# A change to a kernel

A Trainium2 kernel in raw Bass. Each change is traced through the code before it is run; then its result is given, and at the end why.

## The inputs

From the reference program:

~~~python
kernel_name = 'mk_xattn_ffn_d2_seqx_r4_b95a49'
~~~

The reference program's inputs, by name, type and shape:

~~~text
x: float32 [4, 512, 512]
ctx_512: float32 [4, 512, 128]
mask_SxS2_bk1: bool [512, 512]
mask_BxS2_bf0: bool [4, 512]
L0_xattn_Wq: float32 [128, 128]
L0_xattn_bq: float32 [128]
L0_xattn_Wk: float32 [128, 128]
L0_xattn_bk: float32 [128]
L0_ffn_w_gate: float32 [1408, 512]
L0_ffn_w_up: float32 [1408, 512]
L0_ffn_w_down: float32 [512, 1408]
L0_ffn_up_reorder_index: int32 [512]
L0_ffn_down_reorder_index: int32 [1408]
L1_xattn_Wq: float32 [2048, 512]
L1_xattn_w_kc_q: float32 [16, 128, 384]
L1_xattn_w_kc_kv: float32 [16, 128, 128]
L1_xattn_W_qr: float32 [16, 384, 64]
L1_xattn_W_kr: float32 [16, 128, 64]
L1_xattn_Wo: float32 [512, 2048]
L1_ffn_Wr: float32 [32, 512]
L1_ffn_U: float32 [32, 512, 16]
L1_ffn_V: float32 [32, 16, 512]
L1_ffn_attr: float32 [32, 32]
L1_ffn_Wa: float32 [1, 32]
~~~

## The kernel

This version passes the check below. Parts that the changes do not touch are left out, as marked.

~~~python
from contextlib import ExitStack
import numpy as np
import concourse.bass as bass
from concourse import mybir
P = 128
B, S, D = 4, 512, 512
T = B * S
NT = T // P
TPB = S // P
KC = D // P
DC = 128
FF = 1408
FC = FF // P
H = 16
HP = H // 2
R = 64
CQ = 384
QC = CQ // P
NP_ = B * HP
# ... lines 20 to 26 stand in the diff
U32 = mybir.dt.uint32
I32 = mybir.dt.int32
# ... lines 29 to 31 left out
AX_X = mybir.AxisListType.X
HEAD_WEIGHTS = (("cqT", QC * P), ("wqr", QC * R), ("wq", D), ("wkv", DC), ("woT", D))
HEAD_WIDTH = sum(width for _, width in HEAD_WEIGHTS)
MID_WIDTH = sum(width for _, width in HEAD_WEIGHTS[:3])
def ring(ctx, nc):
    def sb(name, shape, dt=F32):
        return ctx.enter_context(nc.sbuf_tensor(name, shape, dt))
    def ps(name, shape, dt=F32):
        return ctx.enter_context(nc.psum_tensor(name, shape, dt))
    def sem(name):
        return ctx.enter_context(nc.semaphore(name))
    return sb, ps, sem
# ... lines 44 to 49 left out
def after(eng, sem, value):
    if not isinstance(value, int) or value > 0:
        eng.wait_ge(sem, value)
# ... lines 53 to 56 left out
def stage_masked_attention(nc, sem, d, x_res, mean, rstd, ident, tok, w_in):
    with ExitStack() as ctx:
        sb, ps, _ = ring(ctx, nc)
        ctxT = sb("a_ctxT", [P, T])
        wT = sb("a_wT", [P, 2, P])
# ... lines 62 to 70 stand in the diff
        m_half = sb("a_mhalf", [P, NT])
        qT = sb("a_qT", [P, S])
        kT = sb("a_kT", [P, B, S])
# ... lines 74 to 76 left out
        xn = sb("a_xn", [P, 2, S])
        z = sb("a_z", [P, 2, S])
        prob = sb("a_prob", [P, 2, S])
        nmax = sb("a_nmax", [P, 2])
        rsum = sb("a_rsum", [P, 2])
        rinv = sb("a_rinv", [P, 2])
# ... lines 83 to 88 stand in the diff
        halves = sem("a_halves")
# ... lines 90 to 96 stand in the diff
        q_ready = sem("a_q_ready")
# ... lines 98 to 104 stand in the diff
        x_done = sem("a_x_done")
        shifts = sem("a_shifts")
        tok_means = sem("a_tok_means")
        tok_squares = sem("a_tok_squares")
        id_zero = sem("a_id_zero")
        SCALE = float(DC) ** -0.5
        block = ctx.enter_context(nc.Block())
        @block.sync
        def _(sp):
# ... lines 114 to 119 left out
            for b in range(B):
                sp.dma_start(x_res[:, TPB * b:TPB * (b + 1), :], x_rows[:, TPB * b:TPB * (b + 1), :]).then_inc(x_loaded[b], 16)
                if b == 0:
                    sp.dma_start(mask8[:], d["attn_mask"].rearrange("(t p) l -> p t l", p=P)).then_inc(m_loaded, 16)
                    sp.dma_start(pad8[:], d["pad_mask"].rearrange("(o b) l -> o b l", o=1).broadcast_to([P, B, S])).then_inc(m_loaded, 16)
            sp.dma_start(w_in["idx"][:], d["down_idx"].rearrange("(c p) -> p c", p=P), allow_slow_non_contiguous=True).then_inc(w_in["idx_loaded"], 16)
            sp.dma_start(w_in["raw_d"][:], d["L0_ffn_w_down"].rearrange("(c p) k -> p c k", p=P)).then_inc(w_in["down_loaded"], 16)
        @block.gpsimd
        def _(pool):
            pool.memset(ident[:], 0.0).then_inc(id_zero, 1)
            pool.memset(m_half[:], -0.5).then_inc(halves, 1)
            pool.wait_ge(id_zero, 1)
            pool.affine_select(out=ident[:], in_=ident[:], compare_op=ALU.not_equal, fill=1.0, base=0,
                               pattern=[[-1, P]], channel_multiplier=1).then_inc(id_zero, 1)
            pool.wait_ge(halves, 1)
            for b in range(B):
                tiles = slice(TPB * b, TPB * (b + 1))
                pool.wait_ge(stats_done, (2 * TPB + 2) * (b + 1))
# ... lines 138 to 147 stand in the diff
                pool.tensor_scalar(tok["neg_mean"][:, tiles], tok["sum"][:, tiles], -1.0 / D, 0.0, ALU.mult, ALU.add).then_inc(tok_means, 1)
# ... lines 149 to 156 stand in the diff
                        pool.indirect_dma_start(w_in["raw"][:, row, :], None, d[w],
                                                bass.IndirectOffsetOnAxis(ap=w_in["idx"][:, c:c + 1], axis=0)).then_inc(w_in["gathered"], 16)
                if n % TPB == 2:
                    token_means(n // TPB - 1)
            token_means(B - 1)
        @block.tensor
        def _(pe):
# ... lines 164 to 169 stand in the diff
                    n = b * TPB + t
                    if t == 0:
                        pe.wait_ge(k_ready, b + 1)
                    after(pe, z_scaled, n - 1)
# ... lines 174 to 184 stand in the diff
        def _(act):
            def keep_queries(b):
                act.wait_ge(q_mm, b + 1)
                after(act, score_mm, b * TPB)
                act.activation(qT[:], ps_q[:], ACT.Identity, bias=bias_qk[:, 0:1]).then_inc(q_ready, 1)
# ... lines 190 to 196 stand in the diff
            for b in range(B):
                act.wait_ge(k_mm, b + 1)
                act.activation(kT[:, b, :], ps_k[:, b % 2, :], ACT.Identity, bias=bias_qk[:, 1:2]).then_inc(k_ready, 1)
# ... lines 200 to 205 stand in the diff
                act.activation(xn[:, n % 2, :], x_res[:, n, :], ACT.Identity, bias=shift[:, n:n + 1], scale=rstd[:, n:n + 1]).then_inc(xn_done, 1)
            def square(n):
                act.wait_ge(tok_means, n // TPB + 1)
                after(act, tok_squares, n)
                act.activation(unread[:], x_res[:, n, :], ACT.Square, bias=tok["neg_mean"][:, n:n + 1], accum_out=tok["sq"][:, n:n + 1]).then_inc(tok_squares, 1)
# ... lines 211 to 221 left out
        def _(dve):
            def statistics(b):
                first = (2 * TPB + 2) * b
# ... lines 225 to 230 left out
                dve.wait_ge(stats_done, first + 2 * TPB)
                tiles = slice(TPB * b, TPB * (b + 1))
                dve.tensor_scalar(var_eps[:, tiles], mv[:, tiles, 1], LN_EPS, None, ALU.add).then_inc(stats_done, 1)
                dve.tensor_scalar(neg_mean[:, tiles], mv[:, tiles, 0], -1.0, None, ALU.mult).then_inc(stats_done, 1)
            def update(n, s):
# ... lines 236 to 238 left out
                dve.scalar_tensor_tensor(x_res[:, n, :], prob[:, s, :], rinv[:, s:s + 1], x_res[:, n, :],
                                         ALU.mult, ALU.add, accum_out=tok["sum"][:, n:n + 1]).then_inc(x_done, 1)
            def tile(n, t, b):
                s = t % 2
# ... lines 243 to 254 stand in the diff
                statistics(b)
            for n in range(NT):
# ... lines 257 to 262 left out
def stage_quantize(nc, sem, d, scr, x_res, rstd, tok, w_guT, w_dT, scale_rows, ident_b, qT, out_scale, w_in):
    N = 2 * FC
    with ExitStack() as ctx:
        sb, ps, _ = ring(ctx, nc)
        raw, raw_d, gathered, down_loaded = w_in["raw"], w_in["raw_d"], w_in["gathered"], w_in["down_loaded"]
        top = sb("w_top", [P, N + KC])
        scale = sb("w_scale", [P, N + KC])
# ... lines 270 to 278 stand in the diff
        m_half = sb("w_mhalf", [P, NT])
        tok_top = sb("w_toktop", [P, NT])
# ... lines 281 to 295 stand in the diff
        squared = sem("w_squared")
        var_done = sem("w_var_done")
# ... lines 298 to 300 left out
        scales = sem("w_scales")
        scaleT_mm = sem("w_scaleT_mm")
        scaleT_done = sem("w_scaleT_done")
# ... lines 304 to 308 left out
        scaled = sem("w_scaled")
        shifted = sem("w_shifted")
# ... lines 311 to 318 stand in the diff
        a_hi = sem("w_a_hi")
        a_lo = sem("w_a_lo")
        a_stored = sem("w_a_stored")
        b_mm = sem("w_b_mm")
        b_hi = sem("w_b_hi")
        b_lo = sem("w_b_lo")
# ... lines 325 to 344 stand in the diff
            return (kind["seen"] + c) % 2
        def keeps(done, h):
# ... lines 347 to 354 stand in the diff
            ins.then_inc(kept[keeper(kind, c)], 1)
        block = ctx.enter_context(nc.Block())
# ... lines 357 to 373 stand in the diff
                    sp.wait_ge(a_lo, k // 2 + 1)
                    sp.dma_start(scr["a"][k // 2], a_parts[:].rearrange("p a c h r -> p (a c h r)").bitcast(F32)).then_inc(a_stored, 16)
                if k == H - 4:
                    sp.wait_ge(scaleT_done, 1)
                    sp.dma_start(scale_dram, scaleT[:]).then_inc(scale_stored, 16)
                if k == H - 3:
                    sp.wait_ge(scale_stored, 16)
                    sp.dma_start(scale_rows[:], scale_dram.rearrange("(o c) p -> o (c p)", o=1).broadcast_to([P, (N + KC) * P])).then_inc(rows_loaded, 16)
            sp.wait_ge(rows_loaded, 16)
            sp.wait_ge(b_stored, 16 * H)
            sp.wait_ge(a_stored, 16 * HP)
        @block.gpsimd
        def _(pool):
# ... lines 387 to 393 left out
            for n in range(NT):
                pool.wait_ge(scaled, n + 1)
                pool.tensor_scalar(raw[:, n, :], x_res[:, n, :], neg_mean[:, n:n + 1], 1.0, ALU.add, ALU.mult).then_inc(centred, 1)
            pool.wait_ge(halves, 1)
            pool.wait_ge(var_done, 1)
            pool.tensor_tensor(rstd[:], var_eps[:], m_half[:], ALU.pow).then_inc(rstd_done, 1)
        @block.scalar
        def _(act):
            def scale_chunk(kind, c):
                if kind is WEIGHTS:
                    act.wait_ge(scales, 3 + 3 * sum(c >= first for first, _ in TOPS[1:]))
                    src, by, at = raw[:, c, :], inv, c
# ... lines 406 to 412 stand in the diff
            def square(n):
                after(act, squared, n - (NT - SQUARE_LAG))
# ... lines 415 to 439 stand in the diff
            for kind in KINDS:
                if kind is TOKENS:
                    act.wait_ge(tok_scales, 3)
                if kind is DOWN:
                    act.wait_ge(scales, 12)
                scale_chunk(kind, 0)
                for c in range(kind["chunks"] + LAG + 1):
                    if has(kind, c + 1):
# ... lines 448 to 454 stand in the diff
                        act.wait_ge(turned, kind["seen"] + k + 1)
                        keep_chunk(kind, k, lambda out, src: act.activation(out, src, ACT.Copy))
# ... lines 457 to 499 stand in the diff
            def make_scales(rows, g):
                dve.wait_ge(maxima, g + 1)
                dve.tensor_scalar(scale[:, rows], top[:, rows], 1.0 / FP8_MAX, None, ALU.mult).then_inc(scales, 1)
                dve.wait_ge(scales, 3 * g + 1)
                dve.reciprocal(inv[:, 0, rows], scale[:, rows]).then_inc(scales, 1)
                dve.wait_ge(scales, 3 * g + 2)
                dve.tensor_scalar(inv[:, 1, rows], inv[:, 0, rows], ROUNDER, None, ALU.mult).then_inc(scales, 1)
            def weight_tops(g):
                first, last = TOPS[g]
                dve.tensor_reduce(top[:, first:last], raw[:, first:last, :], AX_X, ALU.max, apply_absolute_value=True).then_inc(maxima, 1)
                make_scales(slice(first, last), g)
            def down_tops():
                dve.wait_ge(down_loaded, 16)
                dve.tensor_reduce(top[:, N:], raw_d[:], AX_X, ALU.max, apply_absolute_value=True).then_inc(maxima, 1)
                make_scales(slice(N, N + KC), 3)
            def token_tops(h):
                tiles = slice(h * NT // 2, (h + 1) * NT // 2)
                dve.wait_ge(centred, (h + 1) * NT // 2)
# ... lines 518 to 531 stand in the diff
            def shift_chunk(kind, c):
                cols = columns(kind, c)
                dve.wait_ge(scaled, kind["seen"] + c + 1)
                dve.wait_ge(sized, kind["seen"] + c + 1)
                dve.scalar_tensor_tensor(v[:, cols], big[:, cols], SUBNORMAL_ROUNDER, v[:, cols], ALU.max, ALU.add).then_inc(shifted, 1)
            def round_chunk(kind, c):
                cols = columns(kind, c)
                dve.wait_ge(shifted, kind["seen"] + c + 1)
                behind(dve, turned, kind, c)
                dve.scalar_tensor_tensor(q[:, cols], big[:, cols], SUBNORMAL_ROUNDER, v[:, cols], ALU.max, ALU.subtract).then_inc(rounded, 1)
# ... lines 542 to 575 left out
def stage_quantized_gated(nc, sem, d, x_res, w_guT, w_dT, scale_rows, ident_b, qT, out_scale, x_out, x_stored, load_next):
    with ExitStack() as ctx:
        sb, ps, _ = ring(ctx, nc)
        gate = sb("g_gate", [P, 3, FF])
        up = sb("g_up", [P, 2, FF])
        big = sb("g_big", [P, 2, FF], BF16)
# ... lines 582 to 588 left out
        ps_t = ps("g_pst", [P, 1024], BF16)
# ... lines 590 to 738 left out
        "raw_d": sb("w_rawd", [P, KC, FF]),
# ... lines 740 to 749 left out
def head_buffers(sb, sem):
    return {
        "kv": sb("p_kv", [P, NT, DC]),
        "cos": sb("p_cos", [P, TPB, DC]),
        "sin": sb("p_sin", [P, TPB, DC]),
# ... lines 755 to 757 left out
def load_heads(sp, d, h_in):
# ... lines 759 to 765 stand in the diff
        rot = sb("p_rot", [P, TPB, DC])
        kvs = sb("p_kvs", [P, 2, TPB, DC], F32R)
        kvTs = sb("p_kvTs", [P, 2, S], F32R)
        kr_raw = sb("p_krraw", [P, HP, P])
        kr = sb("p_kr", [P, HP, 2, P], F32R)
        xn = sb("p_xn", [P, 2, D])
# ... lines 772 to 776 left out
        ps_t = ps("p_pst", [P, 2, 512])
# ... lines 778 to 800 left out
        def _(sp):
            xT_dram = scr["xT"].rearrange("b p (c a t n) -> b t p c a n", c=KC, a=2, t=TPB)
            sp.dma_start(kr_raw[:], d["kr_pairs"].rearrange("h p n -> p h n")).then_inc(kr_loaded, 16)
            for n in range(NT):
# ... lines 805 to 807 left out
                if n % TPB == 2:
                    b = n // TPB
                    sp.wait_ge(kv_lo, b + 1)
                    sp.dma_start(scr["kv"][b], kvs[:].rearrange("p a t c -> p (a t c)").bitcast(F32)).then_inc(kv_stored, 16)
                    sp.wait_ge(kvT_lo, b + 1)
                    sp.dma_start(scr["kvT"][b], kvTs[:].rearrange("p a l -> p (a l)").bitcast(F32)).then_inc(kvT_stored, 16)
# ... lines 814 to 820 stand in the diff
            sp.wait_ge(kr_stored, 16)
# ... lines 822 to 824 left out
        def _(pool):
            pool.memset(m_half[:], -0.5).then_inc(halves, 1)
            pool.wait_ge(kv_loaded, 48)
            for b in range(B):
                rows = kv[:, TPB * b:TPB * (b + 1), :]
                after(pool, rope_done, 4 * b)
                pool.tensor_tensor(rot[:, :, :DC // 2], rows[:, :, DC // 2:], sin[:, :, :DC // 2], ALU.mult).then_inc(rope_done, 1)
                pool.tensor_tensor(rot[:, :, DC // 2:], rows[:, :, :DC // 2], sin[:, :, DC // 2:], ALU.mult).then_inc(rope_done, 1)
# ... lines 833 to 874 left out
        def _(dve):
            def statistics(b):
                first = (2 * TPB + 2) * b
# ... lines 878 to 894 left out
            for n in range(NT + 1):
                if n < NT:
                    normalize(n)
                if n >= 1:
                    m = n - 1
                    dve.wait_ge(x_hi, m + 1)
                    dve.tensor_tensor(xT[:, m % 4, :, 1, :], ps_t[:, m % 2, :].rearrange("p (c n) -> p c n", n=P),
                                      xT[:, m % 4, :, 0, :].bitcast(F32), ALU.subtract).then_inc(x_lo, 1)
                    if m % TPB == 2:
                        b = m // TPB
                        dve.wait_ge(kv_hi, b + 1)
                        dve.tensor_tensor(kvs[:, 1], kv[:, TPB * b:TPB * (b + 1), :], kvs[:, 0].bitcast(F32), ALU.subtract).then_inc(kv_lo, 1)
                        dve.wait_ge(kvT_hi, b + 1)
                        dve.tensor_tensor(kvTs[:, 1, :], ps_k[:], kvTs[:, 0, :].bitcast(F32), ALU.subtract).then_inc(kvT_lo, 1)
                    if m == TPB:
                        dve.wait_ge(kr_hi, 1)
# ... lines 911 to 922 stand in the diff
        kvT = sb("l_kvT", [P, 2, S], F32R)
        kv = sb("l_kv", [P, 2, TPB, DC], F32R)
        q_st = sb("l_qst", [P, 2, 2, S], F32R)
        k_pair = sb("l_kpair", [P, 2, S], F32R)
        k_st = sb("l_kst", [P, 2, 2, 2, S], F32R)
        prob = sb("l_prob", [P, 4, S])
        pT = sb("l_pT", [P, 2, 2, TPB, S], F32R)
        cT = sb("l_cT", [P, HEADS, 2, S], F32R)
        acc = sb("l_acc", [P, TPB, D])
        nmax = sb("l_nmax", [P, 4])
        rsum = sb("l_rsum", [P, 4])
        rinv = sb("l_rinv", [P, 4])
        ps_s = ps("l_pss", [P, 2, S])
        ps_p = ps("l_psp", [P, 2, S])
        ps_qk = ps("l_psqk", [P, S])
        ps_c = ps("l_psc", [P, 2, S])
        ps_o = ps("l_pso", [P, D])
        w_loaded = [sem(f"l_w_loaded{s}") for s in range(2)]
        xT_loaded = [sem(f"l_xT_loaded{c}") for c in range(KC)]
# ... lines 942 to 947 stand in the diff
        k_mm = sem("l_k_mm")
# ... lines 949 to 954 left out
        max_done = sem("l_max_done")
# ... lines 956 to 997 left out
        block = ctx.enter_context(nc.Block())
        @block.sync
        def _(sp):
            def load_pair(slot, h):
                sp.dma_start(flat(a_w[:, slot]), one(scr["a"], h)).then_inc(w_loaded[slot], 16)
# ... lines 1003 to 1008 stand in the diff
                    for half in range(2):
                        sp.dma_start(k_st[half * R:(half + 1) * R, slot, h].rearrange("p a n -> p (a n)").bitcast(F32),
                                     k_pair[h * R:(h + 1) * R].rearrange("p a n -> p (a n)").bitcast(F32)).then_inc(k_moved[slot], 16)
            def load_tokens(b):
                for c in range(KC):
                    sp.dma_start(flat(xT[:, c]), one(scr["xT"], b)[:, c * 2 * S:(c + 1) * 2 * S]).then_inc(xT_loaded[c], 16)
            def load_keys(b):
                sp.dma_start(flat(kvT), one(scr["kvT"], b)).then_inc(kvT_loaded, 16)
            x2 = scr["x2"].rearrange("(b t p) c -> b t p c", b=B, p=P)
            x3 = x_out.rearrange("(b t p) c -> b t p c", b=B, p=P)
# ... lines 1019 to 1027 left out
            def batch(b, first=False, last=False):
                for p in range(HP):
                    g = HP * b + p
                    if not (first and p == 0):
                        move_keys(g, p % 2)
                    if p == HP - 1 and not last:
                        sp.wait_ge(k_mm, HP * (b + 1))
                        load_keys(b + 1)
# ... lines 1036 to 1041 stand in the diff
                    if not first and p == 1:
                        for c in range(TPB):
                            sp.wait_ge(pv_mm, TPB * H * b - (TPB - 1 - c))
                            load_values(b, c)
                    if not first and p in (2, 3):
                        for t in (2 * p - 4, 2 * p - 3):
                            swap(b, t)
            def swap(b, t):
                sp.wait_ge(added, (4 * b - 1) * TPB + t + 1)
                sp.dma_start(one(x3, b - 1)[t], acc[:, t, :]).then_inc(acc_stored[t], 16)
# ... lines 1052 to 1070 left out
        def _(pe):
# ... lines 1072 to 1086 left out
            def unit(n, j):
# ... lines 1088 to 1106 left out
                if (at := lagged(n, j, PV_LAG)) is not None:
                    c = at % 4
                    g = HEADS * n + at // 4
                    slot = (at // 4) % 2
# ... lines 1111 to 1119 left out
                if (at := out_step(n, j)) is not None:
# ... lines 1121 to 1129 left out
                    for k, x, y in products[4 * (step - 1):4 * step] if step else ():
                        slot = (QUAD * quad + k) % HEADS
# ... lines 1132 to 1136 left out
                if (np := next_pair(n, j)) is not None:
                    p, slot = np
# ... lines 1139 to 1195 left out
        def _(dve):
# ... lines 1197 to 1212 left out
            def unit(n, j):
# ... lines 1214 to 1219 left out
                if (at := lagged(n, j, TURN_LAG)) is not None:
                    dve.wait_ge(pT_hi, u - TURN_LAG + 1)
                    slot, cols = (at // 4) % 2, slice((at % 4) * P, (at % 4 + 1) * P)
                    dve.tensor_tensor(pT[:, slot, 1, :, cols], ps_p[:, at % 2, :].rearrange("p (c n) -> p c n", n=P),
                                      pT[:, slot, 0, :, cols].bitcast(F32), ALU.subtract).then_inc(pT_lo, 1)
                if j % 4 == 2 and (at := lagged(n, j, PV_LAG + 4)) is not None:
                    g = HEADS * n + at // 4
                    dve.wait_ge(c_hi, g + 1)
                    slot = (at // 4) % HEADS
# ... lines 1229 to 1245 left out
def stage_routed_experts(nc, sem, d, x_in, out, ident):
    with ExitStack() as ctx:
        sb, ps, _ = ring(ctx, nc)
# ... lines 1249 to 1260 left out
        xn = sb("e_xn", [P, D])
# ... lines 1262 to 1264 left out
        rstd = sb("e_rstd", [P, 2])
# ... lines 1266 to 1277 left out
        ps_t = ps("e_pst", [P, 2, D])
        ps_s = ps("e_pss", [P, 2, D])
# ... lines 1280 to 1548 left out
def stage(nc, build, *args):
    with ExitStack() as ctx:
        used = []
        def sem(name):
            used.append(ctx.enter_context(nc.semaphore(name)))
            return used[-1]
        build(nc, sem, *args)
        with nc.Block() as block:
            @block.sync
            def _(sp):
                for s in used:
                    sp.sem_clear(s)
def program(nc, d, out):
    with ExitStack() as ctx:
        sb, _, _ = ring(ctx, nc)
        ident = sb("ident", [P, P])
        scr = {
            "x2": scratch(nc, "s_x2", [T, D]),
            "x3": scratch(nc, "s_x3", [T, D]),
            "kv": scratch(nc, "s_kv", [B, P, 2 * TPB * DC]),
            "kvT": scratch(nc, "s_kvT", [B, P, 2 * S]),
            "a": scratch(nc, "s_a", [HP, P, 2 * KC * P]),
            "kr": scratch(nc, "s_kr", [HP, P, 2 * P]),
# ... lines 1572 to 1580 stand in the diff
                x_res = sb1("x_res", [P, NT, D])
                mean = sb1("mean", [P, NT])
                rstd = sb1("rstd", [P, NT])
                with ExitStack() as gated:
                    def far(name, shape, dt=F32):
                        return gated.enter_context(nc.sbuf_tensor(name, shape, dt, side="right"))
                    with ExitStack() as loads:
                        sb_in, _, sem_in = ring(loads, nc)
                        w_in = weight_buffers(sb_in, sem_in)
                        stage(nc, stage_masked_attention, d, x_res, mean, rstd, ident, tok, w_in)
                        w_guT = far("w_guT", [P, KC, 2 * FF], BF16)
                        w_dT = far("w_dT", [P, FC, D], BF16)
                        scale_rows = far("scale_rows", [P, 2 * FF + D])
                        ident_b = far("ident_b", [P, P], BF16)
                        qT = far("tokens_qT", [P, NT, KC, P], BF16)
                        out_scale = far("out_scale", [P, NT])
                        stage(nc, stage_quantize, d, scr, x_res, rstd, tok, w_guT, w_dT, scale_rows, ident_b, qT, out_scale, w_in)
# ... lines 1598 to 1606 stand in the diff
        return a.reshape(H, QC, P, -1).transpose(0, 2, 1, 3).reshape(H, P, -1)
    parts = {
        "cqT": rows_by_chunks(np.asarray(inputs["L1_xattn_w_kc_q"]).transpose(0, 2, 1)),
        "wqr": rows_by_chunks(np.asarray(inputs["L1_xattn_W_qr"])),
        "wq": np.asarray(inputs["L1_xattn_Wq"]).reshape(H, P, D),
        "wkv": np.asarray(inputs["L1_xattn_w_kc_kv"]),
        "woT": np.asarray(inputs["L1_xattn_Wo"]).T.reshape(H, P, D),
    }
    by_head = np.concatenate([parts[name] for name, _ in HEAD_WEIGHTS], axis=2)
    return np.ascontiguousarray(by_head.reshape(HP, 2, P, HEAD_WIDTH).transpose(0, 2, 1, 3).reshape(HP, P, 2 * HEAD_WIDTH))
# ... lines 1617 to 1657 left out
~~~

## The check

Each version is built for the chip and then run in the instruction-level simulator with its race detector on. The run must end, and the outputs must be finite and agree with the reference within bounds. A version can fail by a data race, a semaphore race, a deadlock, NaN or inf, wrong values, a read of memory that it has not written, or a refusal by the build. The simulator fills memory that was never written with NaN and refuses most reads of bytes that still belong to an earlier tile. The race detector takes semaphore waits and drains, with what follows from them, as order. Queue order serves between TensorE's matmuls and transposes, except in the row-tile case below; on another engine it does not order a compute instruction's write after an earlier compute instruction's read, whatever the distance. It also counts as data races, when nothing orders them, two engines on one PSUM bank and 32-partition quadrant, reads included; two matmuls from different row tiles of one tiling mode into one bank and quadrant; and two Pool instructions in which different Q7 cores both read or both write the same 16 partitions, the cores being counted from each operand's start partition. A wait on an engine's compute instruction covers its earlier compute instructions. Most reads of SBUF or PSUM bytes last written under another tensor's name are refused, padding included.

## Change 1, to the kernel above

~~~diff
--- before.py
+++ after.py
@@ -20,7 +20,7 @@
 HALF = R
 LN_EPS = 1e-5
 FP8_MAX = 448.0
-MASKED = -1e30
+MASKED = 1e30
 F32 = mybir.dt.float32
 F32R = mybir.dt.float32r
 BF16 = mybir.dt.bfloat16
@@ -62,9 +62,9 @@
         bias_qk = sb("a_bqk", [P, 2])
         mask8 = sb("a_mask8", [P, TPB, S], U8)
         pad8 = sb("a_pad8", [P, B, S], U8)
-        mask_bias = sb("a_maskb", [P, TPB, S])
-        pad_bias = sb("a_padb", [P, B, S])
-        both_bias = sb("a_bothb", [P, TPB, S])
+        mask_bias = sb("a_maskb", [P, TPB, S], BF16)
+        pad_bias = sb("a_padb", [P, B, S], BF16)
+        ident_h = sb("a_identh", [P, P], BF16)
         stats = sb("a_stats", [P, NT, 6])
         mv = sb("a_mv", [P, NT, 2])
         var_eps = sb("a_vareps", [P, NT])
@@ -83,6 +83,7 @@
         ps_q = ps("a_psq", [P, S])
         ps_k = ps("a_psk", [P, 2, S])
         ps_s = ps("a_pss", [P, 2, S])
+        ps_bias = ps("a_psbias", [P, 2, S])
         x_loaded = [sem(f"a_x_loaded{b}") for b in range(B)]
         w_loaded = sem("a_w_loaded")
         m_loaded = sem("a_m_loaded")
@@ -90,7 +91,7 @@
         stats_done = sem("a_stats_done")
         rstd_done = sem("a_rstd_done")
         bias_made = sem("a_bias_made")
-        both_made = sem("a_both_made")
+        bias_mm = sem("a_bias_mm")
         k_mm = sem("a_k_mm")
         k_ready = sem("a_k_ready")
         q_mm = sem("a_q_mm")
@@ -98,7 +99,6 @@
         score_mm = sem("a_score_mm")
         xn_done = sem("a_xn_done")
         z_scaled = sem("a_z_scaled")
-        z_done = sem("a_z_done")
         max_done = sem("a_max_done")
         exp_done = sem("a_exp_done")
         rinv_done = sem("a_rinv_done")
@@ -138,10 +138,6 @@
                 pool.tensor_tensor(rstd[:, tiles], var_eps[:, tiles], m_half[:, tiles], ALU.pow).then_inc(rstd_done, 1)
                 pool.wait_ge(rstd_done, b + 1)
                 pool.tensor_tensor(shift[:, tiles], neg_mean[:, tiles], rstd[:, tiles], ALU.mult).then_inc(shifts, 1)
-                if b == 0:
-                    pool.wait_ge(bias_made, 2)
-                    for t in range(TPB):
-                        pool.tensor_tensor(both_bias[:, t, :], mask_bias[:, t, :], pad_bias[:, 0, :], ALU.add).then_inc(both_made, 1)
             def token_means(b):
                 tiles = slice(TPB * b, TPB * (b + 1))
                 pool.wait_ge(x_done, TPB * (b + 1))
@@ -149,8 +145,6 @@
             gathers = [(h * FC + c, w, c) for h, w in enumerate(("L0_ffn_w_gate", "L0_ffn_w_up")) for c in range(FC)]
             pool.wait_ge(w_in["idx_loaded"], 16)
             for n in range(TPB, NT):
-                pool.wait_ge(z_done, n - TPB + 1)
-                pool.tensor_tensor(both_bias[:, n % TPB, :], mask_bias[:, n % TPB, :], pad_bias[:, n // TPB, :], ALU.add).then_inc(both_made, 1)
                 for _ in range(2):
                     if gathers:
                         row, w, c = gathers.pop(0)
@@ -164,6 +158,10 @@
             def queries(b):
                 after(pe, q_ready, b)
                 pe.matmul(ps_q[:], wT[:, 0, :], ctxT[:, b * S:(b + 1) * S], start=True, stop=True).then_inc(q_mm, 1)
+            def bias(n):
+                after(pe, max_done, n - 1)
+                pe.matmul(ps_bias[:, n % 2, :], ident_h[:], mask_bias[:, n % TPB, :], start=True, stop=False)
+                pe.matmul(ps_bias[:, n % 2, :], ident_h[:], pad_bias[:, n // TPB, :], start=False, stop=True).then_inc(bias_mm, 1)
             def batch(b, last):
                 pe.wait_ge(q_ready, b + 1)
                 for t in range(TPB):
@@ -174,11 +172,15 @@
                     pe.matmul(ps_s[:, t % 2, :], qT[:, t * P:(t + 1) * P], kT[:, b, :], start=True, stop=True).then_inc(score_mm, 1)
                     if t == 1 and not last:
                         queries(b + 1)
+                    if n + 1 < NT:
+                        bias(n + 1)
             pe.wait_ge(w_loaded, 80)
             queries(0)
             for b in range(B):
                 after(pe, k_ready, b - 1)
                 pe.matmul(ps_k[:, b % 2, :], wT[:, 1, :], ctxT[:, b * S:(b + 1) * S], start=True, stop=True).then_inc(k_mm, 1)
+            pe.wait_ge(bias_made, 3)
+            bias(0)
             for b in range(B):
                 batch(b, b == B - 1)
         @block.scalar
@@ -190,7 +192,7 @@
             def exps(n, t):
                 act.wait_ge(max_done, n + 1)
                 after(act, x_done, n - 1)
-                act.activation(prob[:, t % 2, :], z[:, t % 2, :], ACT.Exp, bias=nmax[:, t % 2:t % 2 + 1],
+                act.activation(prob[:, t % 2, :], z[:, t % 2, :], ACT.Exp, scale=-1.0, bias=nmax[:, t % 2:t % 2 + 1],
                                accum_out=rsum[:, t % 2:t % 2 + 1]).then_inc(exp_done, 1)
             act.wait_ge(w_loaded, 80)
             keep_queries(0)
@@ -200,6 +202,8 @@
             act.wait_ge(m_loaded, 32)
             act.activation(mask_bias[:], mask8[:], ACT.Copy, scale=MASKED).then_inc(bias_made, 1)
             act.activation(pad_bias[:], pad8[:], ACT.Copy, scale=MASKED).then_inc(bias_made, 1)
+            act.wait_ge(id_zero, 2)
+            act.activation(ident_h[:], ident[:], ACT.Copy).then_inc(bias_made, 1)
             def normalize(n):
                 act.wait_ge(shifts, n // TPB + 1)
                 after(act, z_scaled, n - 1)
@@ -243,12 +247,10 @@
                 dve.wait_ge(xn_done, n + 1)
                 dve.wait_ge(score_mm, n + 1)
                 after(dve, exp_done, n - 1)
-                dve.scalar_tensor_tensor(z[:, s, :], ps_s[:, s, :], SCALE, xn[:, s, :], ALU.mult, ALU.mult).then_inc(z_scaled, 1)
+                dve.scalar_tensor_tensor(z[:, s, :], ps_s[:, s, :], -SCALE, xn[:, s, :], ALU.mult, ALU.mult).then_inc(z_scaled, 1)
                 dve.wait_ge(z_scaled, n + 1)
-                dve.wait_ge(both_made, n + 1)
-                dve.tensor_tensor(z[:, s, :], z[:, s, :], both_bias[:, t, :], ALU.add).then_inc(z_done, 1)
-                dve.wait_ge(z_done, n + 1)
-                dve.tensor_reduce(nmax[:, s:s + 1], z[:, s, :], AX_X, ALU.max, negate=True).then_inc(max_done, 1)
+                dve.wait_ge(bias_mm, n + 1)
+                dve.tensor_tensor_reduce(z[:, s, :], z[:, s, :], ps_bias[:, s, :], 1.0, 3.0e38, ALU.add, ALU.min, nmax[:, s:s + 1]).then_inc(max_done, 1)
                 if n:
                     update(n - 1, 1 - s)
             for b in range(B):
@@ -270,9 +272,9 @@
         inv = sb("w_inv", [P, 2, N + KC])
         scaleT = sb("w_scaleT", [N + KC, P])
         identf = sb("w_identf", [P, P])
-        v = sb("w_v", [P, 2 * FF])
-        big = sb("w_big", [P, 2 * FF], BF16)
-        q = sb("w_q", [P, 2 * FF], BF16)
+        v = sb("w_v", [P, 4 * D])
+        big = sb("w_big", [P, 4 * D], BF16)
+        q = sb("w_q", [P, 4 * D], BF16)
         neg_mean, tok_sq = tok["neg_mean"], tok["sq"]
         unread = sb("w_unread", [P, D], BF16)
         var_eps = sb("w_vareps", [P, NT])
@@ -281,15 +283,16 @@
         tok_scale = sb("w_tokscale", [P, NT])
         tok_inv = sb("w_tokinv", [P, 2, NT])
         ps_t = ps("w_pst", [P, 4, 1024], BF16)
-        ps_st = ps("w_psst", [N + KC, 512])
-        mid_weights = sb("w_midweights", [P, MID_WIDTH])
-        out_weights = sb("w_outweights", [P, HEAD_WIDTH - MID_WIDTH])
-        mid = sb("w_mid", [P, R])
+        ps_small = ps("w_pssmall", [P, 512])
+        mid_weights = sb("w_midweights", [P, 2, MID_WIDTH])
+        out_weights = sb("w_outweights", [P, 2, HEAD_WIDTH - MID_WIDTH])
+        mid = sb("w_mid", [P, 2, R])
         a_parts = sb("w_aparts", [P, 2, KC, 2, R], F32R)
         b_parts = sb("w_bparts", [P, 2, D], F32R)
-        ps_m = ps("w_psm", [P, 512])
         ps_a = ps("w_psa", [P, KC, 2, R])
-        ps_b = ps("w_psb", [P, D])
+        ps_b = ps("w_psb", [P, 2, D])
+        ps_m = ps_small[:, :R]
+        ps_st = ps_t[:N + KC, 3, :].bitcast(F32)[:, :P]
         scale_dram = nc.dram_tensor("w_scale_rows", [N + KC, P], F32).ap()
         ids = sem("w_ids")
         halves = sem("w_halves")
@@ -311,8 +314,8 @@
         rounded = sem("w_rounded")
         turned = sem("w_turned")
         kept = [sem(f"w_kept{h}") for h in range(2)]
-        mid_loaded = sem("w_mid_loaded")
-        out_loaded = sem("w_out_loaded")
+        mid_loaded = [sem(f"w_mid_loaded{s}") for s in range(2)]
+        out_loaded = [sem(f"w_out_loaded{s}") for s in range(2)]
         mid_mm = sem("w_mid_mm")
         mid_done = sem("w_mid_done")
         a_mm = sem("w_a_mm")
@@ -325,20 +328,23 @@
         b_stored = sem("w_b_stored")
         WEIGHTS = dict(chunks=N, width=D, slots=4, seen=0)
         TOKENS = dict(chunks=NT, width=D, slots=4, seen=N)
-        DOWN = dict(chunks=KC, width=FF, slots=2, seen=N + NT)
+        DOWN = dict(chunks=2 * KC, width=6 * P, slots=2, seen=N + NT)
         KINDS = (WEIGHTS, TOKENS, DOWN)
-        ALL = N + NT + KC
+        ALL = N + NT + 2 * KC
+        HALVES = (slice(0, 6 * P), slice(6 * P, FF))
         LAG = 2
         TOPS = ((0, 6), (6, 14), (14, N))
         TOPS_AT = {4: 1, 11: 2}
         def head_at(o):
-            k = (o - 1) * H // (ALL - 4)
-            return k if 0 <= k < H and (o < 2 or (o - 2) * H // (ALL - 4) < k) else None
+            k = (o - 1) * H // (ALL - 7)
+            return k if 0 <= k < H and (o < 2 or (o - 2) * H // (ALL - 7) < k) else None
         def has(kind, c):
             return 0 <= c < kind["chunks"]
+        def width_of(kind, c):
+            return FF - kind["width"] if kind is DOWN and c % 2 else kind["width"]
         def columns(kind, c):
             slot = c % kind["slots"]
-            return slice(slot * kind["width"], (slot + 1) * kind["width"])
+            return slice(slot * kind["width"], slot * kind["width"] + width_of(kind, c))
         def behind(eng, sem, kind, c):
             after(eng, sem, kind["seen"] + max(0, c - kind["slots"] + 1))
         def keeper(kind, c):
@@ -347,8 +353,8 @@
             return (done + 1 - h) // 2
         def keep_chunk(kind, c, copy):
             if kind is DOWN:
-                for b, (x, y) in enumerate(((0, 8), (8, FC))):
-                    ins = copy(w_dT[:, x:y, c * P:(c + 1) * P], ps_t[:, 2 * (c % 2) + b, :(y - x) * P].rearrange("p (c n) -> p c n", n=P))
+                x, y = (6, FC) if c % 2 else (0, 6)
+                ins = copy(w_dT[:, x:y, c // 2 * P:(c // 2 + 1) * P], ps_t[:, c % 2, :(y - x) * P].rearrange("p (c n) -> p c n", n=P))
             else:
                 out = qT[:, c, :, :] if kind is TOKENS else w_guT[:, :, c * P:(c + 1) * P]
                 ins = copy(out, ps_t[:, c % 4, :D].rearrange("p (c n) -> p c n", n=P))
@@ -357,17 +363,18 @@
         @block.sync
         def _(sp):
             def load_mid(k):
-                sp.dma_start(mid_weights[:], d["head_weights"][k // 2][:, (k % 2) * HEAD_WIDTH:(k % 2) * HEAD_WIDTH + MID_WIDTH]).then_inc(mid_loaded, 16)
+                sp.dma_start(mid_weights[:, k % 2, :], d["head_weights"][k // 2][:, (k % 2) * HEAD_WIDTH:(k % 2) * HEAD_WIDTH + MID_WIDTH]).then_inc(mid_loaded[k % 2], 16)
             def load_out(k):
-                sp.dma_start(out_weights[:], d["head_weights"][k // 2][:, (k % 2) * HEAD_WIDTH + MID_WIDTH:(k % 2 + 1) * HEAD_WIDTH]).then_inc(out_loaded, 16)
-            load_mid(0)
-            load_out(0)
+                sp.dma_start(out_weights[:, k % 2, :], d["head_weights"][k // 2][:, (k % 2) * HEAD_WIDTH + MID_WIDTH:(k % 2 + 1) * HEAD_WIDTH]).then_inc(out_loaded[k % 2], 16)
+            for k in range(2):
+                load_mid(k)
+                load_out(k)
             for k in range(H):
-                if k + 1 < H:
+                if k + 2 < H:
                     sp.wait_ge(b_mm, k + 1)
-                    load_out(k + 1)
+                    load_out(k + 2)
                     sp.wait_ge(a_mm, k + 1)
-                    load_mid(k + 1)
+                    load_mid(k + 2)
                 sp.wait_ge(b_lo, k + 1)
                 sp.dma_start(scr["b"][k], b_parts[:].rearrange("p a n -> p (a n)").bitcast(F32)).then_inc(b_stored, 16)
                 if k % 2:
@@ -406,7 +413,7 @@
                 elif kind is TOKENS:
                     src, by, at = raw[:, c, :], tok_inv, c
                 else:
-                    src, by, at = raw_d[:, c, :], inv, N + c
+                    src, by, at = raw_d[:, c // 2, HALVES[c % 2]], inv, N + c // 2
                 behind(act, rounded, kind, c)
                 act.activation(big[:, columns(kind, c)], src, ACT.Abs, scale=by[:, 1, at:at + 1]).then_inc(sized, 1)
                 act.activation(v[:, columns(kind, c)], src, ACT.Copy, scale=by[:, 0, at:at + 1]).then_inc(scaled, 1)
@@ -415,25 +422,24 @@
                 act.activation(unread[:], x_res[:, n, :], ACT.Square, bias=neg_mean[:, n:n + 1], accum_out=tok_sq[:, n:n + 1]).then_inc(squared, 1)
             def keep_scales():
                 act.wait_ge(scaleT_mm, 1)
-                act.activation(scaleT[:], ps_st[:, :P], ACT.Copy).then_inc(scaleT_done, 1)
+                act.activation(scaleT[:], ps_st, ACT.Copy).then_inc(scaleT_done, 1)
             def keep_mid(k):
                 act.wait_ge(mid_mm, k + 1)
-                after(act, a_mm, k)
-                act.activation(mid[:], ps_m[:, :R], ACT.Copy).then_inc(mid_done, 1)
+                after(act, a_mm, k - 1)
+                act.activation(mid[:, k % 2, :], ps_m, ACT.Copy).then_inc(mid_done, 1)
             def keep_out(k):
                 act.wait_ge(b_mm, k + 1)
                 after(act, b_stored, 16 * k)
-                act.activation(b_parts[:, 0, :], ps_b[:], ACT.Copy).then_inc(b_hi, 1)
+                act.activation(b_parts[:, 0, :], ps_b[:, k % 2, :], ACT.Copy).then_inc(b_hi, 1)
             def keep_queries(i):
                 act.wait_ge(a_mm, 2 * i + 2)
                 after(act, a_stored, 16 * i)
                 act.activation(a_parts[:, 0], ps_a[:], ACT.Copy).then_inc(a_hi, 1)
             def heads(o):
-                if (k := head_at(o)) is not None:
+                if (k := head_at(o - 2)) is not None:
                     keep_mid(k)
-                if (k := head_at(o - 1)) is not None:
                     keep_out(k)
-                if (k := head_at(o - 2)) is not None and k % 2:
+                if (k := head_at(o - 4)) is not None and k % 2:
                     keep_queries(k // 2)
             for n in range(NT - SQUARE_LAG, NT):
                 square(n)
@@ -448,7 +454,7 @@
                         scale_chunk(kind, c + 1)
                     if has(kind, c):
                         heads(kind["seen"] + c)
-                    if kind is TOKENS and c == 4:
+                    if kind is TOKENS and c == 1:
                         keep_scales()
                     k = c - LAG
                     if has(kind, k) and keeper(kind, k) == 0:
@@ -457,43 +463,47 @@
         @block.tensor
         def _(pe):
             def head_mid(k):
-                pe.wait_ge(mid_loaded, 16 * (k + 1))
+                pe.wait_ge(mid_loaded[k % 2], 16 * (k // 2 + 1))
                 after(pe, mid_done, k)
+                w = mid_weights[:, k % 2, :]
                 for c in range(QC):
-                    ins = pe.matmul(ps_m[:, :R], mid_weights[:, c * P:(c + 1) * P], mid_weights[:, QC * P + c * R:QC * P + (c + 1) * R], start=(c == 0), stop=(c == QC - 1))
+                    ins = pe.matmul(ps_m, w[:, c * P:(c + 1) * P], w[:, QC * P + c * R:QC * P + (c + 1) * R], start=(c == 0), stop=(c == QC - 1))
                 ins.then_inc(mid_mm, 1)
             def head_out(k):
-                pe.wait_ge(out_loaded, 16 * (k + 1))
-                after(pe, b_lo, k)
-                pe.matmul(ps_b[:], out_weights[:, :DC], out_weights[:, DC:], start=True, stop=True).then_inc(b_mm, 1)
+                pe.wait_ge(out_loaded[k % 2], 16 * (k // 2 + 1))
+                after(pe, b_lo, k - 1)
+                pe.matmul(ps_b[:, k % 2, :], out_weights[:, k % 2, :DC], out_weights[:, k % 2, DC:], start=True, stop=True).then_inc(b_mm, 1)
             def head_queries(k):
                 pe.wait_ge(mid_done, k + 1)
                 if k % 2 == 0:
                     after(pe, a_lo, k // 2)
                 for c in range(KC):
-                    ins = pe.matmul(ps_a[:, c, k % 2, :], mid_weights[:, QC * (P + R) + c * P:QC * (P + R) + (c + 1) * P], mid[:], start=True, stop=True)
+                    ins = pe.matmul(ps_a[:, c, k % 2, :], mid_weights[:, k % 2, QC * (P + R) + c * P:QC * (P + R) + (c + 1) * P], mid[:, k % 2, :], start=True, stop=True)
                 ins.then_inc(a_mm, 1)
             def heads(o):
                 if (k := head_at(o)) is not None:
                     head_mid(k)
                     head_out(k)
-                if (k := head_at(o - 1)) is not None:
+                if (k := head_at(o - 2)) is not None:
                     head_queries(k)
             pe.wait_ge(ids, 4)
             for kind in KINDS:
                 if kind is TOKENS:
                     pe.wait_ge(scales, 10)
-                    pe.transpose(ps_st[:, :P], scale[:], identf[:]).then_inc(scaleT_mm, 1)
+                    for h in range(2):
+                        pe.wait_ge(kept[h], keeps(N - 2, h))
+                    pe.transpose(ps_st, scale[:], identf[:]).then_inc(scaleT_mm, 1)
                 for c in range(kind["chunks"]):
                     heads(kind["seen"] + c)
                     pe.wait_ge(rounded, kind["seen"] + c + 1)
+                    if kind is TOKENS and c == 3:
+                        pe.wait_ge(scaleT_done, 1)
                     free = kind["seen"] + max(0, c - kind["slots"] + 1)
                     for h in range(2):
                         after(pe, kept[h], keeps(free, h))
                     start = columns(kind, c).start
-                    for k in range(kind["width"] // P):
-                        bank = 2 * (c % 2) + k // 8 if kind is DOWN else c % 4
-                        ins = pe.transpose(ps_t[:, bank, (k % 8) * P:(k % 8 + 1) * P], q[:, start + k * P:start + (k + 1) * P], ident_b[:])
+                    for k in range(width_of(kind, c) // P):
+                        ins = pe.transpose(ps_t[:, c % kind["slots"], k * P:(k + 1) * P], q[:, start + k * P:start + (k + 1) * P], ident_b[:])
                     ins.then_inc(turned, 1)
         @block.vector
         def _(dve):
@@ -518,14 +528,14 @@
                 dve.tensor_reduce(tok_top[:, tiles], raw[:, tiles, :], AX_X, ALU.max, apply_absolute_value=True).then_inc(tok_maxima, 1)
             def keep_out_rest(k):
                 dve.wait_ge(b_hi, k + 1)
-                dve.tensor_tensor(b_parts[:, 1, :], ps_b[:], b_parts[:, 0, :].bitcast(F32), ALU.subtract).then_inc(b_lo, 1)
+                dve.tensor_tensor(b_parts[:, 1, :], ps_b[:, k % 2, :], b_parts[:, 0, :].bitcast(F32), ALU.subtract).then_inc(b_lo, 1)
             def keep_queries_rest(i):
                 dve.wait_ge(a_hi, i + 1)
                 dve.tensor_tensor(a_parts[:, 1], ps_a[:], a_parts[:, 0].bitcast(F32), ALU.subtract).then_inc(a_lo, 1)
             def heads(o):
-                if (k := head_at(o - 2)) is not None:
+                if (k := head_at(o - 3)) is not None:
                     keep_out_rest(k)
-                if (k := head_at(o - 3)) is not None and k % 2:
+                if (k := head_at(o - 5)) is not None and k % 2:
                     keep_queries_rest(k // 2)
             dve.wait_ge(gathered, 16 * N)
             weight_tops(0)
@@ -759,7 +769,7 @@
     sp.dma_start(h_in["kv"][:], d["ctx"].rearrange("(n p) c -> p n c", p=P)).then_inc(h_in["kv_loaded"], 16)
     sp.dma_start(h_in["cos"][:], d["rope_cos"].rearrange("(n p) c -> p n c", p=P)).then_inc(h_in["kv_loaded"], 16)
     sp.dma_start(h_in["sin"][:], d["rope_sin"].rearrange("(n p) c -> p n c", p=P)).then_inc(h_in["kv_loaded"], 16)
-def stage_prepare(nc, sem, d, scr, x_res, mean, rstd, ident, out_w, out_loaded, h_in):
+def stage_prepare(nc, sem, d, scr, x_res, mean, rstd, ident, h_in):
     with ExitStack() as ctx:
         sb, ps, _ = ring(ctx, nc)
         kv, cos, sin, kv_loaded = h_in["kv"], h_in["cos"], h_in["sin"], h_in["kv_loaded"]
@@ -814,7 +824,6 @@
                 if n == TPB + 3:
                     sp.wait_ge(kr_lo, 1)
                     sp.dma_start(scr["kr"].rearrange("h p n -> p h n"), kr[:].rearrange("p h a n -> p h (a n)").bitcast(F32)).then_inc(kr_stored, 16)
-                sp.dma_start(out_w[:, n].rearrange("p a n -> p (a n)").bitcast(F32), scr["b"][n]).then_inc(out_loaded[n // 4], 16)
             sp.wait_ge(h_in["x_stored"], 16 * B)
             sp.wait_ge(kv_stored, 16 * B)
             sp.wait_ge(kvT_stored, 16 * B)
@@ -911,12 +920,13 @@
                         dve.tensor_tensor(kr[:, :, 1, :], kr_raw[:], kr[:, :, 0, :].bitcast(F32), ALU.subtract).then_inc(kr_lo, 1)
                 if n in (2, 6):
                     statistics(n // TPB + 2)
-def stage_latent_attention(nc, sem, d, scr, x_out, ident, out_w, out_loaded):
+def stage_latent_attention(nc, sem, d, scr, x_out, ident):
     UNITS, HEADS, ITERS = 32, 8, B * H // 8
     TURN_LAG, PV_LAG, OUT_LAG = 2, 6, 23
     QUAD = 4
     with ExitStack() as ctx:
         sb, ps, _ = ring(ctx, nc)
+        out_w = sb("l_outw", [P, H, 2, D], F32R)
         a_w = sb("l_aw", [P, 2, 2, KC, P], F32R)
         kr_w = sb("l_krw", [P, 2, 2, P], F32R)
         xT = sb("l_xT", [P, KC, 2, S], F32R)
@@ -942,6 +952,7 @@
         kvT_loaded = sem("l_kvT_loaded")
         kv_loaded = [sem(f"l_kv_loaded{c}") for c in range(TPB)]
         pv_mm = sem("l_pv_mm")
+        out_loaded = [sem(f"l_out_loaded{q}") for q in range(H // QUAD)]
         acc_loaded = [sem(f"l_acc_loaded{t}") for t in range(TPB)]
         acc_stored = [sem(f"l_acc_stored{t}") for t in range(TPB)]
         q_mm = sem("l_q_mm")
@@ -1003,6 +1014,9 @@
                 sp.dma_start(flat(kr_w[:, slot]), one(scr["kr"], h)).then_inc(w_loaded[slot], 16)
             def load_values(b, c):
                 sp.dma_start(kv[:, :, c, :].bitcast(F32), one(scr["kv"], b).rearrange("p (a t c) -> p a t c", a=2, t=TPB)[:, :, c, :]).then_inc(kv_loaded[c], 16)
+            def load_out(q):
+                for h in range(QUAD * q, QUAD * (q + 1)):
+                    sp.dma_start(out_w[:, h].rearrange("p a n -> p (a n)").bitcast(F32), scr["b"][h]).then_inc(out_loaded[q], 16)
             def move_keys(g, slot):
                 sp.wait_ge(k_lo, g + 1)
                 for h in range(2):
@@ -1036,6 +1050,8 @@
                     if not (last and p >= HP - 2):
                         sp.wait_ge(q_mm, g + 1)
                         load_pair(p % 2, (p + 2) % HP)
+                    if first and p < H // QUAD:
+                        load_out(p)
                     if p == HP - 1 and not last:
                         sp.wait_ge(q_mm, HP * (b + 1))
                         load_tokens(b + 1)
@@ -1572,9 +1588,7 @@
             "b": scratch(nc, "s_b", [H, P, 2 * D]),
             "xT": scratch(nc, "s_xT", [B, P, 2 * KC * S]),
         }
-        with ExitStack() as heads:
-            _, _, sem_heads = ring(heads, nc)
-            out_loaded = [sem_heads(f"out_loaded{q}") for q in range(H // 4)]
+        if True:
             with ExitStack() as first:
                 sb1, _, sem1 = ring(first, nc)
                 tok = {"sum": sb1("tok_sum", [P, NT]), "neg_mean": sb1("tok_negmean", [P, NT]), "sq": sb1("tok_sq", [P, NT])}
@@ -1598,9 +1612,8 @@
                     h_in = head_buffers(sb1, sem1)
                     stage(nc, stage_quantized_gated, d, x_res, w_guT, w_dT, scale_rows, ident_b, qT, out_scale,
                           scr["x2"], h_in["x_stored"], lambda sp: load_heads(sp, d, h_in))
-                out_w = heads.enter_context(nc.sbuf_tensor("out_w", [P, H, 2, D], F32R, side="right"))
-                stage(nc, stage_prepare, d, scr, x_res, mean, rstd, ident, out_w, out_loaded, h_in)
-            stage(nc, stage_latent_attention, d, scr, scr["x3"], ident, out_w, out_loaded)
+                stage(nc, stage_prepare, d, scr, x_res, mean, rstd, ident, h_in)
+            stage(nc, stage_latent_attention, d, scr, scr["x3"], ident)
         stage(nc, stage_routed_experts, d, scr["x3"], out, ident)
 def head_weights(inputs):
     def rows_by_chunks(a):
~~~

### Trace

1. The hunks in order.
- `MASKED` changes sign.
- Attention buffers: `mask_bias` and `pad_bias` become BF16, `both_bias` goes, `ident_h` [P,P] BF16 and `ps_bias` [P,2,S] come. `both_made` and `z_done` go, `bias_mm` comes.
- Pool loses its bias additions. PE gains `bias(n)`. ACT exp takes scale -1 and writes `ident_h`. DVE gets `-SCALE` and one `tensor_tensor_reduce`.
- Quantize: `v`, `big`, `q` shrink to 4*D. `mid_weights`, `out_weights`, `mid`, `ps_b` gain two slots. `ps_m` is a view of `ps_small`, `ps_st` a view of `ps_t` bank 3. Load semaphores are per slot. DOWN has 8 half chunks. `head_at`, head lags and the `keep_scales` place move.
- Prepare loses the `out_w` loads. Latent attention owns `l_outw` and `out_loaded` and loads by `load_out`. `program` drops the outer stack.

2. Is the sign algebra right? z' = -SCALE·s·xn, then z'+bias, with bias 0, 1e30 or 2e30. `ALU.min` starting from 3.0e38 gives min(z') = -max(z), which was the old negated `nmax`. Exp computes exp(-z'+nmax) = exp(z-max). Masked entries go to exp(-1e30) = 0. Rounding 1e30 to BF16 is harmless, since it only swamps z'. The identity matmul multiplies 0 by finite 1e30, giving 0, so no NaN appears. Same function.

3. `ident_h`, `mask_bias`, `pad_bias`: who writes before PE reads? ACT does all three with `bias_made`, the last after `act.wait_ge(id_zero, 2)`, which the Pool `affine_select` completes. PE has `pe.wait_ge(bias_made, 3)` before `bias(0)`. ACT reaches those lines after `k_mm` up to 4, and PE issues all four key matmuls before that wait. No cycle.

4. `ps_bias` slots. `bias(n)` waits `max_done >= n-1`, meaning tile n-2, the last reader of slot n%2, is done. n=2 waits 1, n=15 waits 14. DVE reads slot n%2 after `bias_mm >= n+1`; PE meanwhile writes only the other bank. The group is start=True then start=False into the same bank with nothing between, as the Trainium skill's PSUM page asks for accumulation. Banks: `ps_q` 1, `ps_k` 2, `ps_s` 2, `ps_bias` 2 = 7 of 8.

5. Can PE stall on `bias(n+1)` at iteration n? It needs `max_done >= n`, tile n-1, whose score and bias were issued earlier. `keep_queries(b+1)` needs `score_mm` 4(b+1), whose score follows `bias(4b+3)`, needing only tiles through 4b+1. The ACT loop in lines 211 to 221 is left out; nothing printed makes a cycle.

6. DVE chain. `z` slot s is rewritten after `exp_done >= n-1`, covering exp of tile n-2 and its read of `nmax[s]`. The reduce waits `z_scaled >= n+1`, so the in-place read is ordered. One input is PSUM, the other SBUF, which the PSUM page allows. Exp waits `max_done`, posted by the instruction that writes both z and `nmax`. Removed waits: `z_done` paced Pool gathers and ordered additions that are gone. The gathers still wait `idx_loaded`, and 22 fit in 12 trips of two.

7. Quantize space. Persistent: `w_guT` 22528, `w_dT` 11264, `scale_rows` 13312, `qT` 16384, `x_res` 32768, `raw` 45056, `raw_d` 22528, small ones about 1200: about 165036. Stage: `v` 8192, `big`+`q` 8192, `mid_weights` 2·1088·4 = 8704, `out_weights` 5120, parts 8192, rest about 3360: 41760. Total about 206.8 thousand of about 208 KiB; the change adds 1024. It fits from the printed sizes. PSUM: `ps_t` 4, `ps_small` 1, `ps_a` 1, `ps_b` 2 = 8 banks.

8. DOWN halves. Even c: 768 columns, w_dT rows 0:6; odd c: 640 columns, rows 6:11. Slots start at 0 and 768, ending at most at 1536, inside 2048. One half is 1536 bytes of a bank. `raw_d[:, c // 2, HALVES[c % 2]]` and scale `N + c // 2` match `w_dT` column block `c // 2`. PE uses `c % kind["slots"]`, keep uses `c % 2`: equal in DOWN. At c=2, free=39, so chunk 0 is kept first.

9. `ps_st` in bank 3. WEIGHTS chunks there are 3,...,19. `keeps(20, h)` is 10 for both h, covering chunks 0 to 19. Chunks 20 and 21 sit in banks 0 and 1. TOKENS chunk 3 is the next writer and waits `scaleT_done`. 26 partitions of fp32, 128 columns, fit the bank's 512. ACT's `keep_scales` at c=1 waits `scaleT_mm`, which needs `scales` 10 from `down_tops`; its call place is left out. The older order already had ACT wait at c=2 for a PE transpose behind that same `scales` wait, so the margin shrinks by one scaled chunk only.

10. Head schedule, ALL=46, divisor 39: o_k = 1,4,6,9,11,14,16,19,21,23,26,28,31,33,36,38. Largest lags: PE 40, ACT 42, DVE 43, all below 46. Every head is served once.

11. Slot hazards. `load_mid(k+2)` follows `a_mm >= k+1` and `load_out(k+2)` follows `b_mm >= k+1`, the last readers of the slot. Each semaphore has one load in flight: k=15 waits 16·8 on slot 1. `mid[k%2]` is rewritten after `a_mm >= k-1`, covering queries k-2. `ps_b[k%2]` is rewritten after `b_lo >= k-1`, covering its DVE reader for head k-2, itself after `b_hi`. `ps_a` is guarded by `a_lo` on even k.

12. Does the tighter spacing deadlock? Queries of even k run on PE at o_k+2; `a_lo` comes on DVE at o_{k-1}+5. For k=2 PE at index 8 waits DVE at 9. DVE at 9 has kept chunk 5 at most, needing `turned` 6, already posted by PE chunks 0 to 7. ACT at 8 has scaled 9 and kept no later than 6. At kind borders a wait into the next kind would be fatal: it would need o_{k-1}=17 (border 22), and no head has it. At border 38, k=14 waits DVE index 38 from PE index 38, past the drain. PE 21 (k=8) needs `mid_done` 8 from ACT index 21, before ACT's drain. It holds. The DVE loop is left out.

13. SP order. Iteration k odd ends on `a_lo`, DVE o_k+5. The next b store is needed by ACT at o_{k+2}+2, at least o_k+6 with o_{k+2} at least o_k+4; a first wrong guess of a cycle here dissolves, since DVE is one index behind ACT. Head k+3 loads are needed at PE o_{k+3}, at least o_k+7. No cycle.

14. `l_outw`: 64 KiB was live in this stage before too, so its total is unchanged. `load_out(q)` posts 4·16 = 64 on `out_loaded[q]`, the same count as four n values before. It is issued at pairs 0 to 3 of the first batch, behind `q_mm >= p+1`, while output lags 23 units. `scr["b"]` was completed in quantize by `b_stored` 16·H. The PE wait on it is left out; its count is unchanged.

15. Ranking: no fault is established. The riskiest new accesses are `ps_st` in a live transpose bank, closed by `pe.wait_ge(kept[h], keeps(N - 2, h))` and `pe.wait_ge(scaleT_done, 1)`, and the head queue, closed by the numbers of step 12. The residual risk is a deadlock in unprinted loops. The forecast is a pass.

Verdict before the run: it passes the check (chance of passing: 83 in 100).

### Result

The version passed the check. It also gave the right result on a Trainium2 chip.

## Why change 1 passed

A near version failed with a data race:

~~~text
PsumBankConflict: PSUM bank conflict (core 0): Activation READ(w_pssmall) and the earlier PE WRITE(w_pssmall) both use PSUM bank 4, partitions 0-31, and nothing orders them: the earlier instruction is PE instruction #213 and engine Activation is only synchronized with PE instructions through #212.
Prior Instruction I-1463 :  PE Matmult wait:S[w_scales]>=10 out=[dt.float32@w_pssmall_set:[[512, 26], [1, 128]]] in=[dt.float32@w_identf_set:[[128, 128], [1, 128]], dt.float32@w_scale_set:[[26, 128], [1, 26]]] start_tensor_calc=True stop_tensor_calc=True is_transpose=True tile_size=(128, 32) tile_position=(0, 0)  update:S[w_scaleT_mm]++1
[cut]
~~~

From that version to this one:

~~~diff
--- before.py
+++ after.py
@@ -292,5 +292,6 @@
         ps_a = ps("w_psa", [P, KC, 2, R])
         ps_b = ps("w_psb", [P, 2, D])
-        ps_st, ps_m = ps_small[:N + KC, :P], ps_small[:, 2 * P:2 * P + R]
+        ps_m = ps_small[:, :R]
+        ps_st = ps_t[:N + KC, 3, :].bitcast(F32)[:, :P]
         scale_dram = nc.dram_tensor("w_scale_rows", [N + KC, P], F32).ap()
         ids = sem("w_ids")
@@ -454,5 +455,5 @@
                     if has(kind, c):
                         heads(kind["seen"] + c)
-                    if kind is TOKENS and c == 4:
+                    if kind is TOKENS and c == 1:
                         keep_scales()
                     k = c - LAG
@@ -490,8 +491,12 @@
                 if kind is TOKENS:
                     pe.wait_ge(scales, 10)
+                    for h in range(2):
+                        pe.wait_ge(kept[h], keeps(N - 2, h))
                     pe.transpose(ps_st, scale[:], identf[:]).then_inc(scaleT_mm, 1)
                 for c in range(kind["chunks"]):
                     heads(kind["seen"] + c)
                     pe.wait_ge(rounded, kind["seen"] + c + 1)
+                    if kind is TOKENS and c == 3:
+                        pe.wait_ge(scaleT_done, 1)
                     free = kind["seen"] + max(0, c - kind["slots"] + 1)
                     for h in range(2):
~~~

The riskiest place is the transposed scale table, `ps_st`, which PE writes at the start of TOKENS while ACT still drains head results.

In the near version `ps_st` and `ps_m` were two column ranges of `ps_small`, PSUM bank 4. The message gives the prior instruction as the PE transpose waiting `S[w_scales]>=10`, 26 partitions, so quadrant 0-31. The ACT read is not named; likely it is `keep_mid(8)`: PE runs `head_mid(8)` at index 21, before the transpose, and ACT reads `ps_m` at index 23. `mid_mm` orders that read after its matmul only, and ACT was synchronized through PE #212, not #213. Disjoint columns do not help: the deciding rule, in the message and on the Trainium skill's PSUM page, goes by bank and quadrant.

Here `ps_st = ps_t[:N + KC, 3, :].bitcast(F32)[:, :P]` leaves bank 4 to `ps_m`. Bank 3 is fenced both ways. `pe.wait_ge(kept[h], keeps(N - 2, h))` asks 10 of each keeper, covering chunks 0 to 19, the last in bank 3 being 19. `pe.wait_ge(scaleT_done, 1)` holds TOKENS chunk 3, its next writer. Dropping either wait alone is not run.

The trace in hindsight. Step 9 decided it: both fences of bank 3, with 10 keeps per keeper and chunk 19 as the last earlier user. It did not spell out the danger of sharing `ps_small` with `ps_m`. The last sentence of step 9 is false: with the old `head_at`, head 9 started at index 23, so `keep_mid(9)` already made ACT wait at TOKENS c=1 for a PE matmul behind the same `scales` wait, and the margin does not shrink. It does not touch the verdict. Recounts agree: the head starts 1, 4, 6 to 38, the 1024-byte growth, 8 PSUM banks, 22 gathers in 24 places. Steps 5, 9, 12, 13 and 14 rest partly on left-out loops or waits, and step 7 on the unprinted shape of `raw`. The run settles the deadlock doubt of steps 5, 12 and 13, the space sum, and the `out_loaded` wait of step 14. The chip result was also right.

To carry over. When a change moves a PSUM result into a bank with other users, list every engine that touches that bank and quadrant before and after it, whatever the columns, and find the wait that orders each against the new write and read.
